# A change to a kernel

A Trainium2 kernel in raw Bass. Each change is traced through the code before it is run; then its result is given, and at the end why.

## The inputs

From the reference program:

~~~python
kernel_name = 'mk_conv_seq_d2_conv_nchw256_8c8d96'
~~~

The reference program's inputs, by name, type and shape:

~~~text
x: float32 [4, 256, 64, 64]
L0_conv_w1: float32 [128, 256, 7, 7]
L0_conv_b1: float32 [128]
L0_conv_w2: float32 [49, 128, 1, 1]
L0_conv_b2: float32 [49]
L1_conv_w1: float32 [64, 256, 1, 1]
L1_conv_g1: float32 [64]
L1_conv_b1: float32 [64]
L1_conv_w2: float32 [64, 64, 3, 3]
L1_conv_g2: float32 [64]
L1_conv_b2: float32 [64]
L1_conv_w3: float32 [256, 64, 1, 1]
L1_conv_g3: float32 [256]
L1_conv_b3: float32 [256]
~~~

## The kernel

This version passes the check below. Parts that the changes do not touch are left out, as marked.

~~~python
from contextlib import ExitStack
import numpy as np
import concourse.bass as bass
from concourse import mybir
F32 = mybir.dt.float32
F32R = mybir.dt.float32r
ALU = mybir.AluOpType
ACT = mybir.ActivationFunctionType
AX_X = mybir.AxisListType.X
P = 128
B, C, H, W = 4, 256, 64, 64
CB = C // P
K = 7
KK = K * K
KP = KK + 1
MID0 = 128
SH, SW = H // 2, W // 2
SPX = SH * SW
HALF = SPX // 2
HR = SH // 2
PAD = K // 2
NT = SH // 4
MID1 = 64
STEPS = 4 * B
# ... lines 25 to 27 left out
PAIRS = 2 * B
XC = W + 2 * PAD + 2
XLEN = SH * XC + 6
NF = K * KP
BANK = 10 * KP
JN = SW // 4 + 1
SIG = 4 * JN * 16
TWO, ONE, MINUS, HALF1, MHALF, ZERO, INF = range(7)
TAPS = {TWO: (0, 1), ONE: (2, 3), MINUS: (4, 5), HALF1: (6, 7), MHALF: (8, 9), ZERO: (10, 11), INF: (12,)}
NW = 13
DIRECT = {0: 10, 3: 12, 4: 11}
# ... lines 39 to 50 left out
BANKS = {TWO: 0, ONE: 1, MINUS: 2, HALF1: 1, MHALF: 0, ZERO: 2, INF: 1}
CHUNKS = len(ORDER)
NCHUNK = PAIRS * CHUNKS
RING = 5
XBUFS = 3
TBUFS = 2
SLOTS = CHUNKS // 2
LAG = 3
HALVES = 2 * PAIRS + LAG + 1
PXB = 12 * SW
TSTRIDE = PXB + 4
PXSTRIDE = 2 * NT * TSTRIDE - 4
BANDS = P * (PXSTRIDE + 4)
WIN = 10
# ... lines 65 to 68 left out
def chunk_of(k):
    s, c = divmod(k, CHUNKS)
    return s, ORDER[c][0], ORDER[c][1]
def chunk_at(s, point, cb):
    return CHUNKS * s + ORDER.index((point, cb))
BY_POOL = (ONE, MINUS)
# ... lines 75 to 81 stand in the diff
    y1_dram = nc.dram_tensor("y1_dram", (STEPS, MID1, SPX), F32, kind="Internal").ap()
    top = ExitStack()
    with top:
        def sem(name):
            return top.enter_context(nc.semaphore(name))
        def sb(stack, name, shape, dt=F32):
            return stack.enter_context(nc.sbuf_tensor(name, shape, dt))
        ps = top.enter_context(nc.psum_tensor("ps", [P, 8, 512], F32))
# ... lines 90 to 95 stand in the diff
        bn = sb(top, "bn", [P, 8])
        l0 = ExitStack()
        w_hi = sb(l0, "w_hi", [P, CB, NW, NF], F32R)
        w_lo = sb(l0, "w_lo", [P, CB, NW, NF], F32R)
        ring = sb(l0, "ring", [P, RING, 2, SIG], F32R)
        xbuf = sb(l0, "xbuf", [P, XBUFS, XLEN])
        pairs2 = sb(l0, "pairs2", [P, 4 * 8 * JN * 4])
# ... lines 103 to 109 stand in the diff
        edge = sb(l0r, "edge", [P, 8])
        inside = sb(l0r, "inside", [P, 4, K])
        smx = sb(l0r, "smx", [P, 2, 16])
        w2T = sb(l0r, "w2T", [P, KP])
        l0a = ExitStack()
        w1raw = sb(l0a, "w1raw", [P, CB, P, KK])
        wf = sb(l0a, "wf", [P, K, NF])
# ... lines 117 to 127 left out
        xT_hi = sb(l0b, "xT_hi", [P, 4, C], F32R)
        xT_lo = sb(l0b, "xT_lo", [P, 4, C], F32R)
        band_hi = sb(l0b, "band_hi", [P, 4, WIN, SW], F32R)
        band_lo = sb(l0b, "band_lo", [P, 4, WIN, SW], F32R)
        x1 = sb(l0b, "x1", [P, CB, HALF])
        x1_hi = sb(l0b, "x1_hi", [P, CB, HALF], F32R)
        x1_lo = sb(l0b, "x1_lo", [P, CB, HALF], F32R)
        y1 = sb(l0b, "y1", [MID1, 2, HALF])
        logit = sb(l0b, "logit", [P, 4, BANK])
        me = sb(l0b, "me", [P, BANK])
        mo = sb(l0b, "mo", [P, BANK])
        probs = sb(l0b, "probs", [P, 4, 4, KK])
# ... lines 140 to 153 left out
        scale = sb(l1, "scale", [P, 4])
# ... lines 155 to 165 left out
        zeroed, consts, masked = sem("zeroed"), sem("consts"), sem("masked")
        small_loaded, bn_loaded, w1_loaded = sem("small_loaded"), sem("bn_loaded"), [sem("w1_loaded0"), sem("w1_loaded1")]
        bands_zero, edge_done = sem("bands_zero"), sem("edge_done")
        prep_pe, prep_dve = sem("prep_pe"), sem("prep_dve")
        weff_done, whi_done, wf_done, wlo_done = sem("weff_done"), sem("whi_done"), sem("wf_done"), sem("wlo_done")
        v1_hi_done, v1_lo_done = sem("v1_hi_done"), sem("v1_lo_done")
        wmade, wsum_hi_done, wsum_lo_done = sem("wmade"), sem("wsum_hi_done"), sem("wsum_lo_done")
        x_loaded = [sem(f"x_loaded{i}") for i in range(XBUFS)]
        pads_done, a_done, b_done, c_done = sem("pads_done"), sem("a_done"), sem("b_done"), sem("c_done")
        sig_dve, sig_pool, sig_step = sem("sig_dve"), sem("sig_pool"), sem("sig_step")
# ... lines 176 to 182 stand in the diff
        xt_done, xT_hi_done, xT_lo_done = sem("xt_done"), sem("xT_hi_done"), sem("xT_lo_done")
        unit_done, x1_hi_done, x1_done, x1_lo_done = sem("unit_done"), sem("x1_hi_done"), sem("x1_done"), sem("x1_lo_done")
        y_done, yhalf_done, y1_done = sem("y_done"), sem("yhalf_done"), sem("y1_done")
        y1_stat = sem("y1_stat")
        x1_stored, y1_stored = [sem("x1_stored0"), sem("x1_stored1")], sem("y1_stored")
# ... lines 188 to 198 left out
        def schedule(q):
            conv = q // 2 if q < 2 * PAIRS else None
            first = SLOTS * q
            image = q - LAG if 0 <= q - LAG < STEPS else None
            tail = q - LAG - 1 if 0 <= q - LAG - 1 < STEPS else None
            coming = q - LAG + 1 if 0 <= q - LAG + 1 < STEPS else None
            soft = q // 2 - 1 if q % 2 == 0 and 0 <= q // 2 - 1 < PAIRS else None
            return conv, first, image, tail, coming, soft
# ... lines 207 to 213 left out
        def xflat(i):
            return xbuf[:, i % XBUFS, :]
# ... lines 216 to 219 left out
        def comb(s, i):
            return COMBOS * s + i + 1
# ... lines 222 to 225 left out
        def band_rows(t):
            lo, hi = band_cols(t)
            return slice((lo - SW) // SW, (hi - SW) // SW)
        def window_of(cols):
            return cols.rearrange("p (r f j) -> p r j f", f=4, j=8)
        def by_fours(tile):
            return tile.rearrange("p r (j f) -> p r j f", f=4)
        def wait_slot(eng, g, t):
            if t >= 4:
# ... lines 235 to 240 stand in the diff
            return y[64 * a:64 * a + 64, i, :].rearrange("p (r c) -> p r c", c=SW)
        def store_out(sp, u):
# ... lines 243 to 255 left out
        def _(sp):
# ... lines 257 to 303 left out
            def spill(s, first):
                sp.wait_ge(comb_done, comb(s, C_ZERO - 1 if first == 1 else C_INF))
                if s:
                    sp.wait_ge(add_done, 2 * s)
                cols = slice(1, 3) if first == 1 else slice(0, 4, 3)
                sp.dma_start(up[0:P - 2, cols, :], logit[2:P, cols, 0:3 * KP]).then_inc(spilled, 16)
                sp.dma_start(dn[2:P, cols, :], logit[0:P - 2, cols, BANK - 3 * KP:BANK]).then_inc(spilled, 16)
# ... lines 311 to 320 left out
            def load_raw(g, h):
# ... lines 322 to 326 left out
                src = bass.AP(tensor=bands.tensor, offset=(8 * h + g % 2) * TSTRIDE,
# ... lines 328 to 333 left out
            def store_y(g):
                sp.wait_ge(y1_done, 2 * g + 2)
                sp.dma_start(y1_dram[g], y1[:, :, :].rearrange("m h e -> m (h e)")).then_inc(y1_stored, 16)
            def load_y(i, last):
                n, a, b = i // 4, (i // 2) % 2, i % 2
                sp.wait_ge(y1_stored, 16 * (i + 1))
# ... lines 340 to 349 stand in the diff
                    load_xq(image, 2)
                if q % 2 == 1 and conv is not None:
                    load_x(2 * conv + XBUFS)
                if tail is not None:
                    store_y(tail)
# ... lines 355 to 400 left out
        def _(pool):
            for t in (ident[:, :], gavg[:, :], up[:, :, :], dn[:, :, :], w2T[:, KK:KP], b2row[:, KK:KP]):
# ... lines 403 to 412 stand in the diff
                    pool.wait_ge(masked, i)
                pool.affine_select(out=t, in_=t, compare_op=ALU.not_equal, fill=value, base=off, pattern=[[-1, P]],
                                   channel_multiplier=1).then_inc(masked, 1)
            pool.wait_ge(masked, len(puts))
            pool.memset(wide[:, :, :, :], 0.0).then_inc(zeroed, 1)
            def signal(k):
                s, point, cb = chunk_of(k)
                if point not in BY_POOL:
                    return
                pool.wait_ge(b_done, 2 * s + cb + 1)
                if k >= TBUFS:
                    pool.wait_ge(sig_lo_done, k - TBUFS + 1)
                two = pairs2.rearrange("p (m t b) -> p m t b", t=2, b=2)
                pool.tensor_tensor(whole[:, k % TBUFS, :].rearrange("p (m b) -> p m b", b=2), two[:, :, 1, :], two[:, :, 0, :],
                                   ALU.add if point == ONE else ALU.subtract).then_inc(sig_pool, 1)
            def sig_lo(k):
                pool.wait_ge(sig_hi_done, k + 1)
                pool.tensor_tensor(split(k, 1), positions(whole[:, k % TBUFS, :], 0, 2), split(k, 0).bitcast(F32), ALU.subtract
# ... lines 431 to 438 stand in the diff
                    return
                pool.wait_ge(sig_dve, signals(chunk_at(s, INF, cb)))
                pool.memset(xflat(i)[:, 0:2 * PAD], 0.0).then_inc(pads_done, 1)
                pool.memset(xflat(i)[:, XC - 2:XC - 2 + (SH - 1) * XC].rearrange("p (r c) -> p r c", c=XC)[:, :, 0:8], 0.0).then_inc(pads_done, 1)
                pool.memset(xflat(i)[:, SH * XC - 2:XLEN], 0.0).then_inc(pads_done, 1)
            def filter_lo(i):
                cb, j = divmod(i, len(WHOLES))
                pool.wait_ge(wsum_hi_done, i + 1)
# ... lines 447 to 466 stand in the diff
                slot(k)
            pool.wait_ge(chunk_done, NCHUNK)
            pool.wait_ge(sig_lo_done, NCHUNK)
# ... lines 470 to 481 left out
        def _(act):
            def copy(dst, src):
                return act.activation(dst, src, ACT.Copy)
# ... lines 485 to 491 stand in the diff
                    act.wait_ge(chunk_done, k - RING + 1)
                copy(split(k, 0), positions(whole[:, k % TBUFS, :], 0, 2)).then_inc(sig_hi_done, 1)
            def whole_hi(i):
                cb, j = divmod(i, len(WHOLES))
                act.wait_ge(wmade, MADE[6] * cb + WHOLE_AT[j])
                copy(w_hi[:, cb, WHOLES[j], :], wsum[:, i % 3, :]).then_inc(wsum_hi_done, 1)
            for i in range(CB * K):
# ... lines 499 to 514 stand in the diff
            def x_out(g, h):
                act.wait_ge(unit_done, len(UNITS) * g + (5 if h == 0 else 10))
                if h == 1:
                    act.wait_ge(y_done, 2 * g + 1)
                elif g:
                    act.wait_ge(y_done, 2 * g)
                for cb in range(CB):
                    copy(x1_hi[:, cb, :], psX[cb]).then_inc(x1_hi_done, 1)
                if h == 1:
                    act.wait_ge(x1_stored[0], 16 * (g + 1))
                elif g:
                    act.wait_ge(x1_stored[1], 16 * g)
                for cb in range(CB):
                    copy(x1[:, cb, :], psX[cb]).then_inc(x1_done, 1)
# ... lines 529 to 580 stand in the diff
                for a in range(2):
                    rows = slice(64 * a, 64 * a + 64)
                    for dst, ty in v2_blocks(v2_hi)[3 * a:3 * a + 3]:
                        copy(dst, v2_of(rows, ty)).then_inc(v_hi_done, 1)
                    copy(v3_hi[rows, a, :], psR[1][rows, C:2 * C]).then_inc(v_hi_done, 1)
# ... lines 586 to 628 left out
        def _(pe):
# ... lines 630 to 639 left out
            pe.wait_ge(prep_dve, 2)
            pe.matmul(psB[:, 0:KP], b1bc[:, :], w2T[:, :], start=True, stop=False)
            pe.matmul(psB[:, 0:KP], ones[:, :], b2row[:, :], start=False, stop=True).then_inc(prep_pe, 1)
            for i in range(CB * K):
# ... lines 644 to 655 stand in the diff
                s, point, cb = chunk_of(k)
                taps = TAPS[point]
                if part == 0:
                    if k in (0, 3):
                        pe.wait_ge(wlo_done, len(DIRECT) * (cb + 1))
                        pe.wait_ge(wsum_hi_done, len(WHOLES) * (cb + 1))
                        pe.wait_ge(wsum_lo_done, len(WHOLES) * (cb + 1))
                    pe.wait_ge(sig_lo_done, k + 1)
# ... lines 664 to 672 stand in the diff
                    at = 16 * (JN * rho + q)
                    hi, lo = (ring[:, k % RING, i, at:at + P] for i in range(2))
                    w = taps[q]
                    mm = mm3(ps[:, BANKS[point], KP * rho:KP * rho + NF], hi, lo, w_hi[:, cb, w, :], w_lo[:, cb, w, :],
                             (cb, q, rho) == (0, 0, 0), (cb, q, rho) == (CB - 1, len(taps) - 1, 3), skip_group_check=True)
                if part == 1:
                    mm.then_inc(chunk_done, 1)
            def band_T(g, t):
# ... lines 681 to 708 stand in the diff
                lo, hi = window(h, t)
                win = slice(lo - (4 * t - PAD), hi - (4 * t - PAD))
                for cb in range(CB):
                    cols = slice(cb * P, (cb + 1) * P)
                    mm = mm3(psX[cb][:, (lo - HR * h) * SW:(hi - HR * h) * SW],
                             xT_hi[:, t % 4, cols], xT_lo[:, t % 4, cols],
                             band_hi[:, t % 4, win, :], band_lo[:, t % 4, win, :],
                             first, t == TILES[h][-1], skip_group_check=True)
# ... lines 717 to 727 stand in the diff
                conv, first, image, tail, coming, soft = schedule(q)
                for part in range(2 * SLOTS + 1):
# ... lines 730 to 760 stand in the diff
                pe.wait_ge(v_loaded, 16 * 4)
                pe.wait_ge(comb_done, COMBOS * PAIRS)
                for k in range(2):
                    for t in range(6 - 3 * k):
                        mm = pe.transpose(psR[k][:, t * MID1:(t + 1) * MID1], v2raw[:, :, 6 * k + t::9],
                                          ident[0:MID1, 0:MID1])
                    if k == 1:
                        for cb in range(CB):
                            mm = pe.transpose(psR[1][:, C + cb * P:C + (cb + 1) * P], v3raw[:, cb, :, :], ident[:, :])
# ... lines 770 to 819 left out
        @block.vector
# ... lines 821 to 827 stand in the diff
                dve.tensor_reduce(edge[:, i:i + 1], cols, AX_X, ALU.add).then_inc(edge_done, 1)
            dve.wait_ge(edge_done, 6)
            dve.tensor_tensor(edge[:, 0:2], edge[:, 0:2], edge[:, 4:6], ALU.add).then_inc(edge_done, 1)
# ... lines 831 to 842 left out
            dve.tensor_copy(w2T[:, 0:KK], psU[:, 0:KK]).then_inc(prep_dve, 1)
            dve.wait_ge(v1_hi_done, 2)
            for kb in range(CB):
# ... lines 846 to 852 stand in the diff
                    dve.wait_ge(wmade, counted[0])
                dve.scalar_tensor_tensor(out=out, in0=a, scalar=factor, in1=b, op0=ALU.mult, op1=ALU.add).then_inc(wmade, 1)
# ... lines 855 to 865 left out
            def signal(k):
                s, point, cb = chunk_of(k)
                i = 2 * s + cb
                if point in BY_POOL:
                    return
                if k >= TBUFS:
                    dve.wait_ge(sig_lo_done, k - TBUFS + 1)
                dst = whole[:, k % TBUFS, :].rearrange("p (m b) -> p m b", b=2)
                at = [every_fourth(xflat(i), t) for t in range(6)]
                def make(factor, a, b, done):
                    dve.scalar_tensor_tensor(out=dst, in0=a, scalar=factor, in1=b, op0=ALU.mult, op1=ALU.add).then_inc(done, 1)
                if point == TWO:
                    dve.wait_ge(x_loaded[i % XBUFS], 16 * (i // XBUFS + 1))
                    if i >= XBUFS:
                        dve.wait_ge(pads_done, 3 * (i - XBUFS + 1))
                    make(-1.25, at[3], at[5], sig_step)
# ... lines 882 to 888 stand in the diff
                s, cb = divmod(i, 2)
                dve.wait_ge(sig_dve, signals(chunk_at(s, TWO, cb)))
                n = 2 * (SH * XC // 2 + 2)
                flat = xflat(i)
# ... lines 893 to 900 left out
            def signal_slot(k):
                k += RING - 1
                if 0 <= k < NCHUNK:
                    signal(k)
                    s, point, cb = chunk_of(k)
                    if point == TWO:
                        ab_of(2 * s + cb)
            for i in range(CB * K):
                cb, v = divmod(i, K)
                if v in DIRECT:
# ... lines 911 to 920 stand in the diff
                    signal_slot(-1)
# ... lines 922 to 953 stand in the diff
                dve.wait_ge(comb_done, COMBOS * (s + 1))
                for i, (t, r0) in enumerate(((up, 4), (dn, 3))):
                    part = logit[:, :, r0 * KP:(r0 + 3) * KP]
# ... lines 957 to 966 left out
            def softmax_end(s):
                dve.wait_ge(exp_done, s + 1)
                m = smx.rearrange("p i (w r) -> p i w r", r=4)
                dve.tensor_reduce(m[:, 0], probs[:, :, :, :], AX_X, ALU.add).then_inc(norm_done, 1)
# ... lines 971 to 984 stand in the diff
            def xT(g, pt):
# ... lines 986 to 1043 stand in the diff
                    rows = slice(64 * a, 64 * a + 64)
                    for k in range(3 * a, 3 * a + 3):
                        (lo, ty), (hi, _) = v2_blocks(v2_lo)[k], v2_blocks(v2_hi)[k]
                        minus(lo, v2_of(rows, ty), hi.bitcast(F32)).then_inc(v_lo_done, 1)
# ... lines 1048 to 1117 left out
def kernel(**inputs):
# ... lines 1119 to 1122 left out
    for name in _INS:
        a = np.ascontiguousarray(inputs[name])
        arrays[f"in_{name}"] = a
        args.append(nc.dram_tensor(f"in_{name}", a.shape, mybir.dt.from_np(a.dtype), kind="ExternalInput").ap())
    args.append(nc.dram_tensor("out_0", (B, C, H, W), F32, kind="ExternalOutput").ap())
# ... lines 1128 to 1130 left out
~~~

## The check

Each version is built for the chip and then run in the instruction-level simulator with its race detector on. The run must end, and the outputs must be finite and agree with the reference within bounds. A version can fail by a data race, a semaphore race, a deadlock, NaN or inf, wrong values, a read of memory that it has not written, or a refusal by the build. The simulator fills memory that was never written with NaN and refuses most reads of bytes that still belong to an earlier tile.

## Change 1, to the kernel above

~~~diff
--- before.py
+++ after.py
@@ -75,7 +75,7 @@
 def signals(k):
     mine = chunk_of(k)[1] in BY_POOL
     return sum((chunk_of(i)[1] in BY_POOL) == mine for i in range(k + 1))
-(C_ONE, C_BIAS, C_SUM, C_DIFF, C_TWO), C_HALF, C_MHALF, C_ZERO, C_INF, COMBOS = range(5), 8, 12, 16, 17, 18
+(C_ONE, C_SUM, C_DIFF, C_TWO), C_EVEN, C_ODD, C_HALF, C_ZERO, C_INF, COMBOS = range(4), 7, 8, 9, 13, 14, 15
 def build(nc, x, w1, b1, w2, b2, v1, g1, c1, v2, g2, c2, v3, g3, c3, out):
     bands = nc.dram_tensor("bands", (BANDS,), F32, kind="Internal").ap()
     x1_dram = nc.dram_tensor("x1_dram", (STEPS, CB, P, SPX), F32, kind="Internal").ap()
@@ -90,6 +90,7 @@
         psR = [ps[:, 0, :], ps[:, 1, :]]
         psX = [ps[:, 3, :], ps[:, 4, :]]
         psXT, psB, psU = ps[:, 5, :], ps[:, 6, :], ps[:, 7, :]
+        psW = [ps[:, 3, :], ps[:, 4, :], ps[:, 7, :], ps[:, 6, :]]
         ident = sb(top, "ident", [P, P])
         gavg = sb(top, "gavg", [P, P])
         stats1 = sb(top, "stats1", [MID1, 2 * STEPS, 6])
@@ -103,7 +104,7 @@
         whole = sb(l0, "whole", [P, TBUFS, SIG])
         l0r = ExitStack()
         v1pack = sb(l0r, "v1pack", [P, CB, P], F32R)
-        bias = sb(l0r, "bias", [P, KP])
+        bias = sb(l0r, "bias", [P, BANK])
         wide = sb(l0r, "wide", [P, 4, 4, K * SW])
         up = sb(l0r, "up", [P, 4, 3 * KP])
         dn = sb(l0r, "dn", [P, 4, 3 * KP])
@@ -176,7 +177,7 @@
         sig_hi_done, sig_lo_done, chunk_done = sem("sig_hi_done"), sem("sig_lo_done"), sem("chunk_done")
         comb_done, spilled, add_done = sem("comb_done"), sem("spilled"), sem("add_done")
         max_done, sub_done, exp_done = sem("max_done"), sem("sub_done"), sem("exp_done")
-        norm_done, probs_done = sem("norm_done"), sem("probs_done")
+        norm_done, probs_done, half_done = sem("norm_done"), sem("probs_done"), sem("half_done")
         scattered, raw_loaded = sem("scattered"), [sem("raw_loaded0"), sem("raw_loaded1")]
         bt_done, band_hi_done, band_lo_done = sem("bt_done"), sem("band_hi_done"), sem("band_lo_done")
         xq_loaded = [sem("xq_loaded0"), sem("xq_loaded1")]
@@ -235,6 +236,29 @@
                 eng.wait_ge(unit_done, len(UNITS) * g + last_unit(t - 4) + 1)
             elif g:
                 eng.wait_ge(unit_done, len(UNITS) * (g - 1) + last_unit(t + 4) + 1)
+        turns = []
+        for q in range(HALVES):
+            conv, first, image, tail, coming, soft = schedule(q)
+            for kind, of, i in (("band", image, 0), ("x", image, 0), ("band", image, 1), ("band", image, 2),
+                                ("proj", tail, 1), ("x", image, 1), ("band", image, 3), ("band", image, 4),
+                                ("x", image, 2), ("band", image, 5), ("band", image, 6), ("x", image, 3),
+                                ("band", image, 7), ("proj", image, 0)):
+                if of is not None:
+                    turns.append((kind, of, i))
+        turn_of = {t: n for n, t in enumerate(turns)}
+        def turn_bank(kind, g, i):
+            return ps[:, 5 + turn_of[kind, g, i] % 3, :]
+        def take_bank(eng, kind, g, i):
+            n = turn_of[kind, g, i]
+            if n >= 3:
+                before, gb, ib = turns[n - 3]
+                if before == "band":
+                    eng.wait_ge(band_lo_done, NT * gb + ib + 1)
+                elif before == "x":
+                    eng.wait_ge(xT_lo_done, 4 * gb + ib + 1)
+                else:
+                    eng.wait_ge(y1_done, 2 * gb + ib + 1)
+            return turn_bank(kind, g, i)
         def h1_part(h1, i, a):
             return h1[64 * a:64 * a + 64, i // 2, i % 2, a:a + SH, 1:SW + 1]
         def y_part(i, a):
@@ -340,10 +364,10 @@
                 sp.dma_start(y[64 * a:64 * a + 64, 2 * n + b, :], y1_dram[i]).then_inc(y_loaded[last], 16)
             def half(q):
                 conv, first, image, tail, coming, soft = schedule(q)
+                if soft is not None:
+                    spill(soft, 0)
                 if tail is not None:
                     store_x1(tail, 1)
-                if soft is not None:
-                    spill(soft, 0)
                 if q == 2 * PAIRS:
                     load_v()
                 if image is not None:
@@ -403,10 +427,11 @@
                 pool.memset(t, 0.0).then_inc(consts, 1)
             for t in (ones[:, :], inside[:, :, :]):
                 pool.memset(t, 1.0).then_inc(consts, 1)
+            pool.memset(bias[:, :], 0.0).then_inc(consts, 1)
             for c0, c1 in ((0, 2 * PAD), (2 * PAD + W, XC)):
                 pool.memset(xbuf[:, :, 0:SH * XC].rearrange("p i (r c) -> p i r c", c=XC)[:, :, :, c0:c1], 0.0).then_inc(consts, 1)
             pool.memset(xbuf[:, :, SH * XC:XLEN], 0.0).then_inc(consts, 1)
-            pool.wait_ge(consts, 11)
+            pool.wait_ge(consts, 12)
             puts = [(ident[:, :], 1.0, 0), (gavg[:, :], 0.5, 0), (gavg[:, :], 0.5, 64), (gavg[:, :], 0.5, -64)]
             for i, (t, value, off) in enumerate(puts):
                 if i:
@@ -431,8 +456,12 @@
                                    ).then_inc(sig_lo_done, 1)
             def c_of(i):
                 pool.wait_ge(b_done, i + 1)
-                n = 2 * (SH * XC // 2)
-                pool.tensor_tensor(xflat(i)[:, 0:n], xflat(i)[:, 4:n + 4], xflat(i)[:, 0:n], ALU.subtract).then_inc(c_done, 1)
+                n = SH * XC // 4
+                for j in range(4):
+                    if j:
+                        pool.wait_ge(c_done, 4 * i + j)
+                    a, b = (xflat(i)[:, o + n * j:o + n * (j + 1)] for o in (0, 4))
+                    pool.tensor_tensor(a, b, a, ALU.subtract).then_inc(c_done, 1)
             def pads(i):
                 s, cb = divmod(i, 2)
                 if i + XBUFS >= 2 * PAIRS:
@@ -447,20 +476,35 @@
                 w = WHOLES[j]
                 pool.tensor_tensor(w_lo[:, cb, w, :], wsum[:, i % 3, :], w_hi[:, cb, w, :].bitcast(F32), ALU.subtract
                                    ).then_inc(wsum_lo_done, 1)
+            def x_lo(g, h):
+                for cb in range(CB):
+                    pool.wait_ge(x1_done, 4 * g + 2 * h + cb + 1)
+                    pool.tensor_tensor(x1_lo[:, cb, :], x1[:, cb, :], x1_hi[:, cb, :].bitcast(F32), ALU.subtract
+                                       ).then_inc(x1_lo_done, 1)
             def slot(k):
-                if 0 <= k + RING - 1 < NCHUNK:
+                q, c = divmod(k, SLOTS)
+                conv, first, image, tail, coming, soft = schedule(q)
+                if c == 1 and tail is not None:
+                    x_lo(tail, 1)
+                if c == 6 and image is not None:
+                    x_lo(image, 0)
+                if k + RING - 1 < NCHUNK:
                     signal(k + RING - 1)
-                if 0 <= k + RING - 2 < NCHUNK:
+                if k + RING - 2 < NCHUNK:
                     sig_lo(k + RING - 2)
                 for i in range(2 * PAIRS):
-                    if k == chunk_at(i // 2, TWO, i % 2) - RING + 3:
+                    if i and k == chunk_at(i // 2, TWO, i % 2) - RING + 3:
                         c_of(i)
                     if k == chunk_at(i // 2, INF, i % 2) - RING + 2:
                         pads(i)
+            signal(1)
+            sig_lo(0)
+            signal(2)
+            sig_lo(1)
+            sig_lo(2)
             for i in range(5):
                 filter_lo(i)
-            for k in range(1 - RING, 0):
-                slot(k)
+            c_of(0)
             for i in range(5, CB * len(WHOLES)):
                 filter_lo(i)
             for k in range(NCHUNK):
@@ -485,7 +529,7 @@
             act.wait_ge(prep_pe, 3)
             for kb in range(CB):
                 copy(v1pack[:, kb, 0:MID1], psXT[:, kb * MID1:(kb + 1) * MID1]).then_inc(v1_hi_done, 1)
-            act.wait_ge(consts, 11)
+            act.wait_ge(consts, 12)
             def sig_hi(k):
                 made(act, k)
                 if k >= RING:
@@ -499,16 +543,17 @@
                 cb, v = divmod(i, K)
                 act.wait_ge(weff_done, i + 1)
                 if v in DIRECT:
-                    copy(w_hi[:, cb, DIRECT[v], :], psX[i % 2][:, 0:NF]).then_inc(whi_done, 1)
+                    copy(w_hi[:, cb, DIRECT[v], :], psW[i % 4][:, 0:NF]).then_inc(whi_done, 1)
                 if cb:
                     act.wait_ge(wmade, MADE[3] if v <= 3 else MADE[6])
-                copy(wf[:, v, :], psX[i % 2][:, 0:NF]).then_inc(wf_done, 1)
+                copy(wf[:, v, :], psW[i % 4][:, 0:NF]).then_inc(wf_done, 1)
+                if 1 <= i <= RING - 3:
+                    sig_hi(i - 1)
                 if v in (4, 5):
                     for j in range(3 * (v - 4), min(3 * (v - 3), 5)):
                         whole_hi(len(WHOLES) * cb + j)
-                if (cb, v) == (0, 5):
-                    for k in range(RING - 2):
-                        sig_hi(k)
+                if (cb, v) == (0, 4):
+                    sig_hi(RING - 3)
                 if v == 6:
                     for j in range(5, 10):
                         whole_hi(len(WHOLES) * cb + j)
@@ -529,52 +574,57 @@
             def xT(g, pt):
                 act.wait_ge(xt_done, 4 * g + pt + 1)
                 wait_slot(act, g, 2 * pt + 1)
-                copy(xT_hi[:, 2 * pt % 4:2 * pt % 4 + 2, :], psXT.rearrange("p (t c) -> p t c", c=C)).then_inc(xT_hi_done, 1)
+                copy(xT_hi[:, 2 * pt % 4:2 * pt % 4 + 2, :], turn_bank("x", g, pt).rearrange("p (t c) -> p t c", c=C)
+                     ).then_inc(xT_hi_done, 1)
             def bandhi(g, t):
                 act.wait_ge(bt_done, NT * g + t + 1)
                 wait_slot(act, g, t)
                 lo, hi = band_cols(t)
-                copy(by_fours(band_hi[:, t % 4, band_rows(t), :]), window_of(psB[:, lo:hi])).then_inc(band_hi_done, 1)
+                copy(by_fours(band_hi[:, t % 4, band_rows(t), :]), window_of(turn_bank("band", g, t)[:, lo:hi])).then_inc(band_hi_done, 1)
             def yhalf(g, h):
                 act.wait_ge(y_done, 2 * g + h + 1)
                 if g:
                     act.wait_ge(y1_stored, 16 * g)
-                copy(y1[:, h, :], psU[MID1:P, :]).then_inc(yhalf_done, 1)
+                copy(y1[:, h, :], turn_bank("proj", g, h)[MID1:P, :]).then_inc(yhalf_done, 1)
             def exponentials(s):
                 act.wait_ge(sub_done, s + 1)
                 act.activation(probs[:, :, :, :], probs[:, :, :, :], ACT.Exp).then_inc(exp_done, 1)
+            def half_product(s):
+                act.wait_ge(chunk_done, chunk_at(s, HALF1, CB - 1) + 1)
+                act.wait_ge(comb_done, comb(s, C_EVEN - 1))
+                act.activation(me[:, :], ps[:, BANKS[HALF1], 0:BANK], ACT.Copy, scale=16 / 9).then_inc(half_done, 1)
             def half(q):
                 conv, first, image, tail, coming, soft = schedule(q)
-                for c in range(SLOTS):
+                for part in range(2 * SLOTS):
+                    if part == 0 and tail is not None:
+                        x_out(tail, 1)
+                    if part == 4 and q % 2 == 1 and conv is not None:
+                        half_product(conv)
                     if image is not None:
-                        if c in (0, 1, 2):
-                            bandhi(image, c)
-                    if c == 0 and tail is not None:
-                        x_out(tail, 1)
-                    if c == 0 and image is not None:
-                        xT(image, 0)
-                    if c == 2 and image is not None:
-                        xT(image, 1)
-                    if c == 3 and image is not None:
-                        bandhi(image, 3)
-                    if conv is not None and first + c + RING - 2 < NCHUNK:
-                        sig_hi(first + c + RING - 2)
-                    if c == 1 and tail is not None:
+                        if part in (0, 2, 4):
+                            bandhi(image, part // 2)
+                        if part in (1, 5, 8):
+                            xT(image, part // 3)
+                        if part == 6:
+                            bandhi(image, 3)
+                        if part == 7:
+                            bandhi(image, 4)
+                        if part == 9:
+                            bandhi(image, 5)
+                        if part == 10:
+                            bandhi(image, 6)
+                        if part == 11:
+                            x_out(image, 0)
+                    if part == 6 and tail is not None:
                         yhalf(tail, 1)
-                    if c == 2 and soft is not None:
+                    if part == 6 and soft is not None:
                         exponentials(soft)
-                    if c == 3 and image is not None:
-                        bandhi(image, 4)
-                    if c == 4 and image is not None:
-                        xT(image, 2)
-                        bandhi(image, 5)
-                    if c == 5 and image is not None:
-                        bandhi(image, 6)
-                        x_out(image, 0)
-                    if c == 6 and image is not None:
-                        xT(image, 3)
-                        bandhi(image, 7)
-                        yhalf(image, 0)
+                    if part % 2 and conv is not None and first + part // 2 + RING - 2 < NCHUNK:
+                        sig_hi(first + part // 2 + RING - 2)
+                if image is not None:
+                    xT(image, 3)
+                    bandhi(image, 7)
+                    yhalf(image, 0)
             def prepare():
                 act.wait_ge(corners, 4)
                 act.wait_ge(vt_done, 2)
@@ -644,12 +694,14 @@
                 kb, v = divmod(i, K)
                 if v == 0:
                     pe.wait_ge(w1_loaded[kb], 16)
-                if i >= 2:
-                    pe.wait_ge(wf_done, i - 1)
-                    if (i - 2) % K in DIRECT:
-                        pe.wait_ge(wlo_done, len(DIRECT) * ((i - 2) // K) + sorted(DIRECT).index((i - 2) % K) + 1)
+                if i == 3:
+                    pe.wait_ge(prep_dve, 3)
+                if i >= 4:
+                    pe.wait_ge(wf_done, i - 3)
+                    if (i - 4) % K in DIRECT:
+                        pe.wait_ge(wlo_done, len(DIRECT) * ((i - 4) // K) + sorted(DIRECT).index((i - 4) % K) + 1)
                 for p in range(K):
-                    mm = pe.matmul(psX[i % 2][:, p * KP:(p + 1) * KP], w1raw[:, kb, :, (K - 1 - p) * K + v], w2T[:, :],
+                    mm = pe.matmul(psW[i % 4][:, p * KP:(p + 1) * KP], w1raw[:, kb, :, (K - 1 - p) * K + v], w2T[:, :],
                                    start=True, stop=True)
                 mm.then_inc(weff_done, 1)
             def conv_part(k, part):
@@ -664,9 +716,11 @@
                     if cb == 0:
                         if point in (TWO, ONE, MINUS):
                             if s:
-                                pe.wait_ge(comb_done, comb(s - 1, {TWO: C_ZERO - 1, ONE: C_INF, MINUS: C_ZERO}[point]))
+                                pe.wait_ge(comb_done, comb(s - 1, {TWO: C_ODD, ONE: C_INF, MINUS: C_ZERO}[point]))
+                        elif point == INF:
+                            pe.wait_ge(half_done, s + 1)
                         else:
-                            pe.wait_ge(comb_done, comb(s, {HALF1: C_ONE, MHALF: C_HALF - 1, ZERO: C_DIFF, INF: C_MHALF - 1}[point]))
+                            pe.wait_ge(comb_done, comb(s, {HALF1: C_ONE, MHALF: C_EVEN - 1, ZERO: C_DIFF}[point]))
                 todo = [(q, rho) for q in range(len(taps)) for rho in range(4)]
                 cut = len(todo) // 2
                 for q, rho in todo[:cut] if part == 0 else todo[cut:]:
@@ -681,28 +735,25 @@
                 pe.wait_ge(raw_loaded[0], 16 * (g + 1))
                 if t >= 3:
                     pe.wait_ge(raw_loaded[1], 16 * (g + 1))
-                if g or t:
-                    pe.wait_ge(band_lo_done, NT * g + t)
+                bank = take_bank(pe, "band", g, t)
                 for i in range(3):
                     tile = t - 1 + i
                     if 0 <= tile < NT:
                         src = raw[:, tile, (2 - i) * P:(3 - i) * P]
-                        mm = pe.transpose(psB[:, i * P:(i + 1) * P], src, ident[:, :])
+                        mm = pe.transpose(bank[:, i * P:(i + 1) * P], src, ident[:, :])
                 mm.then_inc(bt_done, 1)
             def x_T(g, pt):
                 pe.wait_ge(xq_loaded[pt % 2], 64 * g + 32 * (pt // 2 + 1))
-                if g or pt:
-                    pe.wait_ge(xT_lo_done, 4 * g + pt)
+                bank = take_bank(pe, "x", g, pt)
                 for t in range(2):
                     for kb in range(CB):
-                        mm = pe.transpose(psXT[:, t * C + kb * P:t * C + (kb + 1) * P],
+                        mm = pe.transpose(bank[:, t * C + kb * P:t * C + (kb + 1) * P],
                                           xq[:, pt % 2, kb, 4 * t:4 * t + 4, g % 2::2], ident[:, :])
                 mm.then_inc(xt_done, 1)
             def unit(g, i):
                 h, t = UNITS[i]
                 first = t == TILES[h][0]
                 if first and (g or h):
-                    pe.wait_ge(x1_lo_done, 4 * g + 2 * h)
                     pe.wait_ge(x1_done, 4 * g + 2 * h)
                 pe.wait_ge(band_lo_done, NT * g + t + 1)
                 pe.wait_ge(xT_lo_done, 4 * g + t // 2 + 1)
@@ -717,11 +768,11 @@
                 mm.then_inc(unit_done, 1)
             def proj(g, h):
                 pe.wait_ge(x1_lo_done, 4 * g + 2 * h + 2)
-                if g or h:
-                    pe.wait_ge(y1_done, 2 * g + h)
+                pe.wait_ge(x1_hi_done, 4 * g + 2 * h + 2)
+                bank = take_bank(pe, "proj", g, h)
                 for cb in range(CB):
                     for j, r in enumerate((x1_hi, x1_lo)):
-                        mm = pe.matmul(psU, v1pack[:, cb, :], r[:, cb, :],
+                        mm = pe.matmul(bank, v1pack[:, cb, :], r[:, cb, :],
                                        start=(cb == 0 and j == 0), stop=(cb == CB - 1 and j == 1))
                 mm.then_inc(y_done, 1)
             def half(q):
@@ -730,31 +781,38 @@
                     if image is not None:
                         if part in (0, 2, 4):
                             band_T(image, part // 2)
-                        if part in (1, 5, 8):
-                            x_T(image, part // 3)
-                        if part == 4:
+                        if part == 1:
+                            x_T(image, 0)
+                    if part == 5 and tail is not None:
+                        proj(tail, 1)
+                    if image is not None:
+                        if part == 5:
                             unit(image, 0)
-                        if part in (6, 7):
-                            band_T(image, part - 3)
-                            unit(image, part - 5)
+                            x_T(image, 1)
+                        if part == 6:
+                            band_T(image, 3)
+                            unit(image, 1)
+                        if part == 7:
+                            band_T(image, 4)
+                        if part == 8:
+                            unit(image, 2)
+                            x_T(image, 2)
                         if part == 9:
                             band_T(image, 5)
                             unit(image, 3)
                         if part == 10:
                             unit(image, 4)
                             band_T(image, 6)
-                        if part == 12:
-                            unit(image, 5)
+                        if part == 11:
                             x_T(image, 3)
                         if part == 13:
+                            unit(image, 5)
                             band_T(image, 7)
+                        if part == 14:
+                            unit(image, 6)
                             proj(image, 0)
-                            unit(image, 6)
-                        if part == 14:
                             for i in (7, 8, 9):
                                 unit(image, i)
-                    if part == 3 and tail is not None:
-                        proj(tail, 1)
                     if conv is not None and part < 2 * SLOTS:
                         conv_part(first + part // 2, part % 2)
             def prepare():
@@ -821,7 +879,7 @@
         def _(dve):
             def minus(dst, a, b):
                 return dve.tensor_tensor(dst, a, b, ALU.subtract)
-            dve.wait_ge(consts, 11)
+            dve.wait_ge(consts, 12)
             dve.wait_ge(masked, 4)
             for i, cols in enumerate((ident[:, 14::16], ident[:, 0::16], ident[:, 0:16], ident[:, P - 16:P],
                                       ident[:, 15::16], ident[:, 1::16])):
@@ -846,7 +904,8 @@
                 minus(v1pack[:, kb, MID1:P], psXT[:, kb * MID1:(kb + 1) * MID1],
                       v1pack[:, kb, 0:MID1].bitcast(F32)).then_inc(v1_lo_done, 1)
             dve.wait_ge(prep_pe, 4)
-            dve.tensor_copy(bias[:, :], psB[:, 0:KP]).then_inc(prep_dve, 1)
+            dve.tensor_copy(bias[:, 3 * KP:7 * KP].rearrange("p (r k) -> p r k", k=KP),
+                            psB[:, 0:KP].unsqueeze(1).to_broadcast([P, 4, KP])).then_inc(prep_dve, 1)
             counted = [0]
             def filter_op(out, factor, a, b):
                 if counted[0]:
@@ -882,7 +941,7 @@
                     dve.wait_ge(sig_step, i + 1)
                     make(0.25, at[1], dst, sig_dve)
                     return
-                dve.wait_ge(c_done, i + 1)
+                dve.wait_ge(c_done, 4 * (i + 1))
                 factor, a, b = {HALF1: (0.5, 1, 2), MHALF: (-0.5, 1, 2), ZERO: (-0.25, 0, 2), INF: (-0.25, 1, 3)}[point]
                 make(factor, at[a], at[b], sig_dve)
             def ab_of(i):
@@ -911,10 +970,10 @@
                     w = DIRECT[v]
                     dve.wait_ge(whi_done, len(DIRECT) * cb + sorted(DIRECT).index(v) + 1)
                     dve.wait_ge(wf_done, i + 1)
-                    minus(w_lo[:, cb, w, :], psX[i % 2][:, 0:NF], w_hi[:, cb, w, :].bitcast(F32)).then_inc(wlo_done, 1)
+                    minus(w_lo[:, cb, w, :], psW[i % 4][:, 0:NF], w_hi[:, cb, w, :].bitcast(F32)).then_inc(wlo_done, 1)
                 if v in (3, 6):
                     filters(cb, v)
-                if (cb, v) == (0, 4):
+                if (cb, v) == (0, 0):
                     for k in range(1 - RING, -1):
                         signal_slot(k)
                 if (cb, v) == (0, 6):
@@ -922,32 +981,27 @@
             def bank(i):
                 return ps[:, i, 0:BANK]
             def combine(s, i):
-                point = (ONE, ONE, MINUS, MINUS, TWO, TWO, TWO, TWO, HALF1, HALF1, HALF1, HALF1,
-                         MHALF, MHALF, MHALF, MHALF, ZERO, INF)[i]
-                dve.wait_ge(chunk_done, chunk_at(s, point, CB - 1) + 1)
+                point = (ONE, MINUS, MINUS, TWO, TWO, TWO, TWO, MHALF, MHALF, None, None, None, None, ZERO, INF)[i]
                 if s or i:
                     dve.wait_ge(comb_done, COMBOS * s + i)
-                m = bank(BANKS[point])
-                if i == C_ONE:
-                    dve.tensor_scalar(me[:, :], m, -2 / 3, None, ALU.mult).then_inc(comb_done, 1)
-                    return
-                if i == C_BIAS:
-                    own = me[:, 3 * KP:7 * KP].rearrange("p (r k) -> p r k", k=KP)
-                    dve.tensor_tensor(own, own, bias[:, :].unsqueeze(1).to_broadcast([P, 4, KP]), ALU.add).then_inc(comb_done, 1)
-                    return
+                if i == C_ONE and s >= 1:
+                    dve.wait_ge(probs_done, s)
                 if i == C_TWO and s:
                     dve.wait_ge(sub_done, s)
-                if i in (C_SUM, C_DIFF):
-                    dst, src, factor = (mo, me, -2 / 9) if i == C_SUM else (me, me, 2 / 9)
-                    dst, src = dst[:, :], src[:, :]
-                elif i < C_HALF:
+                if i == C_EVEN:
+                    dve.wait_ge(half_done, s + 1)
+                if C_HALF <= i < C_ZERO:
+                    y = i - C_HALF
+                    m, dst, src, factor = (me if y % 2 else mo)[:, :], logit[:, y, :], logit[:, y, :], 0.5 ** y
+                else:
+                    dve.wait_ge(chunk_done, chunk_at(s, point, CB - 1) + 1)
+                    m = bank(BANKS[point])
                     y = i - C_TWO
-                    dst, src, factor = logit[:, y, :], (me if y % 2 else mo)[:, :], 2 / 45 * 2 ** y
-                else:
-                    y, factor = ((i - C_HALF, 16 / 9 / 2 ** (i - C_HALF)) if i < C_MHALF else
-                                 (i - C_MHALF, 16 / 15 / (-2) ** (i - C_MHALF)) if i < C_ZERO else
-                                 (0, -2.0) if i == C_ZERO else (3, 1.0))
-                    dst = src = logit[:, y, :]
+                    dst, src, factor = ((logit[:, y, :], (me if y % 2 else mo)[:, :], 2 / 45 * 2 ** y) if C_TWO <= i < C_EVEN else
+                                        {C_ONE: (me[:, :], bias[:, :], -2 / 3), C_SUM: (mo[:, :], me[:, :], -2 / 9),
+                                         C_DIFF: (me[:, :], me[:, :], 2 / 9), C_EVEN: (mo[:, :], me[:, :], 16 / 15),
+                                         C_ODD: (me[:, :], me[:, :], -16 / 15), C_ZERO: (logit[:, 0, :], logit[:, 0, :], -2.0),
+                                         C_INF: (logit[:, 3, :], logit[:, 3, :], 1.0)}[i])
                 dve.scalar_tensor_tensor(out=dst, in0=m, scalar=factor, in1=src, op0=ALU.mult, op1=ALU.add).then_inc(comb_done, 1)
             def softmax_top(s):
                 dve.wait_ge(spilled, 64 * (s + 1))
@@ -971,14 +1025,17 @@
                 dve.wait_ge(norm_done, 3 * s + 1)
                 dve.reciprocal(smx[:, 1, :], smx[:, 0, :]).then_inc(norm_done, 1)
                 dve.wait_ge(norm_done, 3 * s + 2)
-                dve.tensor_tensor(probs[:, :, :, :], probs[:, :, :, :],
-                                  m[:, 1].unsqueeze(3).to_broadcast([P, 4, 4, KK]), ALU.mult).then_inc(norm_done, 1)
+                part = me[:, 0:16 * K].rearrange("p (w r v) -> p w r v", r=4, v=K)
+                dve.tensor_tensor(part, m[:, 1].unsqueeze(3).to_broadcast([P, 4, 4, K]),
+                                  inside[:, :, :].unsqueeze(2).to_broadcast([P, 4, 4, K]), ALU.mult).then_inc(norm_done, 1)
                 dve.wait_ge(norm_done, 3 * s + 3)
-                p = probs.rearrange("p w r (u v) -> p w (r u) v", v=K)
                 if s:
                     dve.wait_ge(scattered, 64 * s)
-                dve.tensor_tensor(wide.rearrange("p w r (u c) -> p w (r u) c", c=SW)[:, :, :, 0:K], p, inside[:, :, :].unsqueeze(2).to_broadcast([P, 4, 4 * K, K]), ALU.mult).then_inc(probs_done, 1)
-            def x_out(g, h):
+                dve.tensor_tensor(wide.rearrange("p w r (u c) -> p (w r) u c", c=SW)[:, :, :, 0:K],
+                                  probs.rearrange("p w r (u v) -> p (w r) u v", v=K),
+                                  me[:, 0:16 * K].rearrange("p (m v) -> p m v", v=K).unsqueeze(2).to_broadcast([P, 16, K, K]),
+                                  ALU.mult).then_inc(probs_done, 1)
+            def x_lo(g, h):
                 for cb in range(CB):
                     dve.wait_ge(x1_done, 4 * g + 2 * h + cb + 1)
                     minus(x1_lo[:, cb, :], psX[cb], x1_hi[:, cb, :].bitcast(F32)).then_inc(x1_lo_done, 1)
@@ -986,58 +1043,55 @@
                 slots = slice(2 * pt % 4, 2 * pt % 4 + 2)
                 dve.wait_ge(xT_hi_done, 4 * g + pt + 1)
                 wait_slot(dve, g, 2 * pt + 1)
-                minus(xT_lo[:, slots, :], psXT.rearrange("p (t c) -> p t c", c=C), xT_hi[:, slots, :].bitcast(F32)
+                minus(xT_lo[:, slots, :], turn_bank("x", g, pt).rearrange("p (t c) -> p t c", c=C), xT_hi[:, slots, :].bitcast(F32)
                       ).then_inc(xT_lo_done, 1)
             def bandlo(g, t):
                 dve.wait_ge(band_hi_done, NT * g + t + 1)
                 wait_slot(dve, g, t)
                 lo, hi = band_cols(t)
-                minus(by_fours(band_lo[:, t % 4, band_rows(t), :]), window_of(psB[:, lo:hi]),
+                minus(by_fours(band_lo[:, t % 4, band_rows(t), :]), window_of(turn_bank("band", g, t)[:, lo:hi]),
                       by_fours(band_hi[:, t % 4, band_rows(t), :].bitcast(F32))).then_inc(band_lo_done, 1)
             def y_out(g, h):
                 dve.wait_ge(yhalf_done, 2 * g + h + 1)
-                dve.tensor_tensor(y1[:, h, :], psU[0:MID1, :], y1[:, h, :], ALU.add).then_inc(y1_done, 1)
+                dve.tensor_tensor(y1[:, h, :], turn_bank("proj", g, h)[0:MID1, :], y1[:, h, :], ALU.add).then_inc(y1_done, 1)
                 dve.wait_ge(y1_done, 2 * g + h + 1)
                 dve.bn_stats(stats1[:, 2 * g + h, :], y1[:, h, :]).then_inc(y1_stat, 1)
             def half(q):
                 conv, first, image, tail, coming, soft = schedule(q)
-                for c in range(SLOTS):
-                    if soft is not None and c == 0:
+                for part in range(2 * SLOTS):
+                    if part == 0 and soft is not None:
                         combine(soft, C_INF)
+                    if part == 0 and tail is not None:
+                        y_out(tail, 0)
                     if conv is not None:
-                        todo = ({5: (C_ONE, C_BIAS), 6: range(C_SUM, C_HALF)} if q % 2 == 0 else
-                                {2: range(C_HALF, C_MHALF), 3: range(C_MHALF, C_ZERO), 6: (C_ZERO,)})
-                        for i in todo.get(c, ()):
+                        todo = ({10: (C_ONE,), 12: range(C_SUM, C_EVEN)} if q % 2 == 0 else
+                                {6: range(C_EVEN, C_ZERO), 12: (C_ZERO,)})
+                        for i in todo.get(part, ()):
                             combine(conv, i)
-                    if image is not None and c in (0, 1, 2):
-                        bandlo(image, c)
-                    if c == 0 and tail is not None:
-                        x_out(tail, 1)
-                    if c == 0 and image is not None:
-                        xT(image, 0)
-                    if c == 1 and soft is not None:
+                    if part == 2 and conv is None and tail is not None:
+                        x_lo(tail, 1)
+                    if part == 4 and soft is not None:
                         softmax_top(soft)
-                    if c == 1 and tail is not None:
+                    if image is not None:
+                        if part in (1, 3, 5):
+                            bandlo(image, part // 2)
+                        if part in (2, 6, 9):
+                            xT(image, part // 3)
+                        if part in (7, 8):
+                            bandlo(image, part - 4)
+                        if part in (10, 11):
+                            bandlo(image, part - 5)
+                    if part == 7 and soft is not None:
+                        softmax_end(soft)
+                    if part == 7 and tail is not None:
                         y_out(tail, 1)
-                    if c == 2 and image is not None:
-                        xT(image, 1)
-                    if c == 2 and soft is not None:
-                        softmax_end(soft)
-                    if c == 3 and image is not None:
-                        bandlo(image, 3)
-                        bandlo(image, 4)
-                    if c == 4 and image is not None:
-                        xT(image, 2)
-                        bandlo(image, 5)
-                    if c == 5 and image is not None:
-                        bandlo(image, 6)
-                        x_out(image, 0)
-                    if c == 6 and image is not None:
-                        xT(image, 3)
-                        bandlo(image, 7)
-                        y_out(image, 0)
-                    if conv is not None:
-                        signal_slot(first + c)
+                    if part == 12 and conv is None and image is not None:
+                        x_lo(image, 0)
+                    if part % 2 and conv is not None:
+                        signal_slot(first + part // 2)
+                if image is not None:
+                    xT(image, 3)
+                    bandlo(image, 7)
             def prepare():
                 dve.wait_ge(v_hi_done, 8)
                 for a in range(2):
~~~

### Trace

1. Hunks in diff order.
- Combination indices: 18 steps become 15, with new `C_EVEN`, `C_ODD`.
- `psW` is four banks 3, 4, 7, 6; `bias` grows to `[P, BANK]`; new semaphore `half_done`.
- `turns`, `turn_bank`, `take_bank`: banks 5, 6, 7 rotate between band, x and proj.
- SP `half`: spill moves ahead of store_x1. Pool: one more memset (`consts` 12), `c_of` in four pieces, new `x_lo`, new start-up order.
- ACT: `psW`, earlier `sig_hi`, `turn_bank`, `half_product` into `me`, new part schedule.
- PE: filter waits at distance 4, chunk-bank waits, `take_bank`, `unit` loses its `x1_lo_done` wait, proj gains `x1_hi_done`, new order.
- DVE: bias broadcast, `c_done` 4 per image, `combine` rewritten, softmax scratch in `me`, `x_lo` replacing `x_out`, new schedule.

2. `consts`: one new memset raises 11 to 12, and the pool, ACT and DVE waits all say 12. `bias` is zeroed before `prep_dve` writes rows 3 to 6, because DVE waits on 12 first. `C_ONE` reads all of `bias` as written memory.

3. `psW`: i=2 uses bank 7, which held `psU`. PE waits `prep_dve` 2 before its bias matmul, after the w2T copy is needed. i=3 uses bank 6 (`psB`) and waits `prep_dve` 3, the bias copy. i=4 waits `wf_done` 1 plus `wlo_done` 1 for v=0. The bank reuse closes there.

4. Start-up cycle? Pool does `signal(1)`, `sig_lo(0)`, `signal(2)`, `sig_lo(1)`, `sig_lo(2)`, then filter_lo. ACT gives `sig_hi(0)` at i=1, `sig_hi(1)` at i=2, and `sig_hi(2)` at i=4 after `whole_hi` 0 to 2. These three fit the three `wsum` slots without a filter_lo. DVE makes its first signals at v=0, before those. The bodies of `filters` and ORDER are left out; nothing printed closes a cycle.

5. `c_of`: n = 32*72/4 = 576. Piece j reads from 576j+4 and writes from 576j, each waiting for the piece before. DVE waits 4(i+1). The counts match: pieces of image i end at 4i+4.

6. Rotation: with both image and tail the order is b0, x0, b1, b2, p1, x1, b3, b4, x2, b5, b6, x3, b7, p0. PE issues parts 0, 1, 2, 4, 5, 5, 6, 7, 8, 9, 10, 11, 13, 14 in the same order. For b7 the third turn back is b5; for p0 it is b6; the next b1 waits on p0 through `y1_done` 2g+1, which DVE gives at part 0 by `y_out(tail, 0)`. No cycle here.

7. `me`: ACT's `half_product` writes it after `comb_done` C_EVEN-1's value, so after its readers in the C_TWO steps. DVE reads it after `half_done`. softmax_end writes `me` at part 7 of an even half, and `C_ONE` at part 10 waits `probs_done` s. PE's INF chunk waits `half_done` s+1 before overwriting bank 1, and TWO waits `C_ODD` for bank 0. The banks are held by those waits.

8. Now the x1 remainder. Pool's `x_lo` reads SBUF only: `x1` and `x1_hi`, both legal for GpSimd, whereas PSUM would not be. It waits on `x1_done`. So for halves 0 to 15, dropping `pe.wait_ge(x1_lo_done, 4 * g + 2 * h)` from `unit` is sound: nobody but ACT reads psX, and `x1_done` covers ACT. Overwriting `x1_lo` is ordered through `y_done` in ACT's `x_out`.

9. Pool's slots run only for k below NCHUNK, so for q up to 15. For q = 16 on, DVE takes over with its own `x_lo`, and its body is `minus(x1_lo[:, cb, :], psX[cb], x1_hi...)`. That one still reads PSUM banks 3 and 4. Does PE still wait for it before restarting the banks?

10. Tail case, q=16: tail 12, image 13. DVE part 2 runs `x_lo(12, 1)`. PE part 5 runs `proj(tail, 1)`, whose first line waits `x1_lo_done` 4*12+4 = 52, and only then `unit(13, 0)`. PE's queue order carries the wait, so this boundary closes.

11. Image case, q=16: DVE part 12 runs `x_lo(13, 0)`, waiting `x1_done` 53 then 54, reading psX[0] then psX[1]. PE part 13 runs `unit(image, 5)` and only part 14 runs `proj(image, 0)`, which holds the `x1_lo_done` 54 wait. Unit 5 is the first of h=1: ACT's `x_out(g, 0)` waits for exactly 5 units, and psX is reused for the second half. Its waits are `x1_done` 4*13+2 = 54, `band_lo_done` and `xT_lo_done`.

12. Could `band_lo_done` or `xT_lo_done` order it indirectly? UNITS is left out, but with PAD 3 and 4-row tiles the second half naturally begins at tile 3: thresholds 8*13+4 and 4*13+2. DVE gives those at parts 7 and 6. Even tile 4 or 5 needs only bandlo 5 (part 10) and xT 2 (part 9). A tile 6 or 7 would require xT(3), whose `wait_slot` needs tile 3's last unit; issued later on PE, that would lock. So no usable tile carries an order from part 12.

13. Other PE waits before part 13: `x_T(image, 3)` at part 11 takes the bank of x2, waiting `xT_lo_done`, given at DVE part 9. No conv chunk is issued at q=16. Nothing between orders DVE's part 12 before PE's part 13.

14. Therefore, once ACT makes `x1_done` 54, two things are released together: DVE's read of psX[1] (and possibly a still running read of psX[0]), and PE's `start` matmuls into the same banks 3 and 4 on all 128 partitions. The Trainium skill's PSUM page says such same bank and quadrant access by TensorE write and VectorE read is a collision, and no order is given by hardware. The removed wait on `x1_lo_done` was precisely this guard. The same pair recurs at q=17 and q=18.

15. Handover of `x1_lo_done` increments from Pool to DVE: Pool's last is `x_lo(12, 0)`, reaching 50. DVE's `x_lo(12, 1)` waits ACT's `x_out(12, 1)`, which waited `y_done` 25, from a proj that waited 50. That is ordered, so no semaphore race.

16. Weighing: no deadlock or build refusal appears in printed lines. Start-up, bank rotation and `me` close. The unguarded read of psX by DVE's `x_lo(image, 0)` against `unit(image, 5)` stands at q = 16, 17, 18, and a detector of unordered accesses should report it whatever the timing. The forecast is a data race on PSUM banks 3 and 4.

Verdict before the run: it fails with a data race (chance of passing: 7 in 100).

### Result

The version deadlocked.

~~~text
DeadlockException: Deadlock detected!
simulate(): machine quiescent with 17 timeline(s) still parked — deadlock:
  Core 0: DVE waits for ACT, ACT waits for PE, PE waits for DVE.
  Core 0: DVE is stuck at I-9566 (EventSemaphore, just before kernel.py:881): xT_hi_done (Sem151) is 2 and must be >= 3. ACT I-1574 (Activation, kernel.py:528) would add 1, but comes 1 instruction after I-1573, where ACT is stuck; 61 more instructions would add to it.
  Core 0: ACT is stuck at I-1573 (EventSemaphore, just before kernel.py:528): xt_done (Sem150) is 2 and must be >= 3. PE I-3785 (Matmult, kernel.py:750) would add 1, but comes 10 instructions after I-3774, where PE is stuck; 61 more instructions would add to it.
  Core 0: PE is stuck at I-3774 (Matmult, kernel.py:681): xT_lo_done (Sem152) is 1 and must be >= 2. DVE I-9567 (TensorTensor, kernel.py:881) would add 1, but comes 1 instruction after I-9566, where
~~~

## Trying a fix

DVE waits for `xT_hi_done` 3, ACT for `xt_done` 3 and PE for `xT_lo_done` 2; the message is cut after PE's entry. DVE's new `if part in (2, 6, 9): xT(image, part // 3)` gives pieces 0, 2, 3, while ACT's 1, 5, 8 give 0, 1, 2. After piece 0, DVE asks for piece 2 of image 0. PE, likely in `unit(0, 2)` before `x_T(0, 2)`, needs piece 1's remainder, which DVE skipped. The index must be 0, 1, 2: `(part - 1) // 3`. The other printed part indices agree. Steps 11 to 14 name another fault: DVE's `x_lo(image, 0)` reads `psX` while `unit(image, 5)` may rewrite it. Reading `x1`, as Pool does, removes that read and keeps the dropped PE wait dropped.

~~~diff
--- before.py
+++ after.py
@@ -1039,5 +1039,5 @@
                 for cb in range(CB):
                     dve.wait_ge(x1_done, 4 * g + 2 * h + cb + 1)
-                    minus(x1_lo[:, cb, :], psX[cb], x1_hi[:, cb, :].bitcast(F32)).then_inc(x1_lo_done, 1)
+                    minus(x1_lo[:, cb, :], x1[:, cb, :], x1_hi[:, cb, :].bitcast(F32)).then_inc(x1_lo_done, 1)
             def xT(g, pt):
                 slots = slice(2 * pt % 4, 2 * pt % 4 + 2)
@@ -1077,5 +1077,5 @@
                             bandlo(image, part // 2)
                         if part in (2, 6, 9):
-                            xT(image, part // 3)
+                            xT(image, (part - 1) // 3)
                         if part in (7, 8):
                             bandlo(image, part - 4)
~~~

DVE now makes pieces 0, 1, 2 in the loop and 3 after it, so PE's wait for 2 is met and each count comes once. `x1` holds the same fp32 values as `psX`, `x1_done` covers the read, and ACT's next write waits for `y_done` behind `proj`. No count or space changes. The deadlock stopped the run at the first image, so later faults in the bank turns, softmax or left-out lines could still show. Chance of passing: 80 in 100.

The patched version passed the check.

The run confirms the two hunks together: the ring of waits is gone and no later fault shows. It does not prove the `x1` hunk alone, since no run reported the `psX` read, and the patched version was not run on a chip. The patch cures the fault at its source, adds no wait and gives up no part of the change. Literal piece numbers on DVE would do as well. That `unit(0, 2)` is the waiting call rests on the left-out `UNITS`, as the try's "likely" says. The ring does not rest on it: in `turns` the third turn before `("x", 0, 2)` is `("x", 0, 1)`, and `take_bank` makes `x_T(0, 2)` itself wait for `xT_lo_done` 2.

## Why change 1 failed

A semaphore wait can end only if the increments that it counts do not depend, through any engine's queue, on what the waiting engine does after it. Here DVE's second increment of `xT_lo_done` stood behind its wait for piece 2, and piece 2 stood behind PE's wait for that increment. Before the change, DVE wrote its pieces as literals, `xT(image, 0)` to `xT(image, 3)`, and all four were there in order. A chip would hang too (not run): the Trainium skill's page on hangs lists unsatisfiable semaphore waits as a cause.

The trace in hindsight. Step 12 went wrong, and step 13 repeats it. Step 12 gives DVE's threshold 4*13+2 at part 6 and "xT 2 (part 9)", assuming that `(2, 6, 9)` with `part // 3` counts 0, 1, 2. Step 6 listed only PE's order before saying "No cycle here", never the `xT` arguments on DVE or ACT, so step 16's claim of no deadlock was unfounded. Copying out all three engines' calls for image 0 would have shown the gap.

The forecast fault, DVE's `x_lo(image, 0)` reading `psX[cb]` while `unit(image, 5)` restarts the bank, lies at q = 16 to 18. The first run stopped at image 0, so no run shows it. The printed waits leave it open if unit 5 uses a tile up to 5, as step 12 argues; the left-out `UNITS` would settle that. The deadlock comes first. The patched version does not have it: its `x_lo` reads `x1[:, cb, :]` in SBUF.

To carry over. When a change moves calls to new parts and computes their index from the part number, evaluate the expression for every listed part on every engine, and compare the resulting sequences for the first image. A list such as `(1, 5, 8)` may divide correctly where `(2, 6, 9)` does not.
